# A change to a kernel

A Trainium2 kernel in raw Bass. Each change is traced through the code before it is run; then its result is given, and at the end why.

## The kernel

This version passes the check below. Parts that the changes do not touch are left out, as marked.

~~~python
from contextlib import ExitStack, contextmanager
import concourse.bass as bass
from concourse import mybir
F32 = mybir.dt.float32
BF16 = mybir.dt.bfloat16
F16 = mybir.dt.float16
I32 = mybir.dt.int32
U32 = mybir.dt.uint32
ALU = mybir.AluOpType
ACT = mybir.ActivationFunctionType
AX_X = mybir.AxisListType.X
RMAX = bass.bass_isa.ReduceOp.max
P = 128
EPS = 1e-5
CHUNK = 5
GT = 8
UP = 256.0
PARTS = ((0, 0), (0, 1), (1, 0))
SLOTS = 4
def held(eng, passed, sem, value):
    eng.wait_ge(sem, value)
    if not isinstance(value, int):
        eng.sem_inc(passed, 1)
class Chain:
    def __init__(self, eng, sem, passed):
        self.eng, self.sem, self.passed = eng, sem, passed
        self.base = 0
        self.n = 0
    def __call__(self, ins):
        ins.then_inc(self.sem, 1)
        self.n += 1
        held(self.eng, self.passed, self.sem, self.base + self.n)
    @contextmanager
    def loop(self, trips, per):
        start = self.n
        with self.eng.Fori(0, trips) as i:
            self.base, self.n = i * per + start, 0
            yield i
            assert self.n == per, (self.n, per)
        self.base, self.n = 0, start + trips * per
def gps_layer(nc, x, src, dst, gW, gb, ggamma, gbeta, wqkv, bqkv, ng, nb, wfc1, bfc1, wfc2, bfc2,
              Wr, br, lng, lnb, W1, b1, W2, b2, out):
    N, D = x.shape
    NE = src.shape[0]
    E, _, H = W1.shape
    HID = wfc1.shape[1]
    K = D // P
    KM = HID // P
    KH = H // P
    T = -(-N // P)
    LAST = N - (T - 1) * P
    NC = T // CHUNK
    G = -(-NE // (P * GT))
    EG = P * GT
    EL = NE - (G - 1) * EG
    EROW, EREM = EL // GT, EL % GT
    HI = 32
    PAD_DST = P * HI + P - 1
    TOPK = 2
    HD = 64
    SCALE = float(HD) ** -0.5
    W = TOPK * N // P + E
    WC = K * H + KH * D
    EARLY = 1
    assert T == NC * CHUNK and D == K * P and 2 * T + 2 == G and G % SLOTS == 0 and G // 2 == T + 1
    table = nc.dram_tensor("h_table", (T * P, D), F32).ap()
    slots = nc.dram_tensor("slot_rows", ((W + 1) * P, D), F32).ap()
    yrows = nc.dram_tensor("expert_rows", (W * P, D), F32).ap()
    with ExitStack() as ctx:
        ctx.enter_context(nc.allow_non_contiguous_dma("index lists of eight edges a partition"))
        def sb(name, shape, dt=F32):
            return ctx.enter_context(nc.sbuf_tensor(name, shape, dt))
        def sem(name):
            return ctx.enter_context(nc.semaphore(name))
# ... lines 75 to 78 left out
        def room(cols):
            a = cursor[0]
            cursor[0] += cols
            assert cursor[0] <= E * WC
            return wall[:, a:a + cols]
# ... lines 84 to 112 left out
        NV = 2 * K + KM + K + 2 * E * K + E * KH
# ... lines 114 to 124 left out
        iota_f = sb("iota_f", [P, P])
        iota_b = sb("iota_b", [P, P], BF16)
        iotap = sb("iotap", [P, 1])
        before = sb("before", [P, P])
        ones = sb("ones", [P, P])
        zeros = room(512)
# ... lines 131 to 172 left out
        r1 = sb("r1", [P, T])
        r2 = sb("r2", [P, T])
# ... lines 175 to 183 left out
        tl = sb("tl", [P, 4, E])
        tl_i = sb("tl_i", [P, E], I32)
        pos_i = sb("pos_i", [P, TOPK, T], I32)
        tile_f = sb("tile_f", [P, W + 1])
        tile_e = sb("tile_e", [P, W + 1], I32)
        acc_flat = acc[:, :, :].rearrange("p t d -> p (t d)")
        c2 = [0]
        def late(cols):
            a = c2[0]
            c2[0] += cols
            assert c2[0] <= (T + 1) * D
            return acc_flat[:, a:a + cols]
        xe = late(D)
        xeT_f = late(D)
        xeT = [late(D // 2).bitcast(F16) for _ in range(2)]
        b2t = late(2 * D).rearrange("p (s d) -> p s d", s=2)
        h_f = late(H)
        h_pair = [late(H // 2).bitcast(F16) for _ in range(2)]
        bcol = late(KH)
        ys = late(D)
        gcol = late(2 * K)
        y1 = wall[:, 0:T * D].rearrange("p (t d) -> p t d", t=T)
        y2 = wall[:, T * D:2 * T * D].rearrange("p (t d) -> p t d", t=T)
        bank = [ctx.enter_context(nc.psum_tensor(f"bank{i}", [P, 512], F32)) for i in range(8)]
        w1e = wall[:, :].rearrange("p (e c) -> p e c", e=E)
        wpair = wall[:, :].bitcast(F16).rearrange("p (n h) -> p n h", h=2)
        NFC = (K * HID + KM * D) // 1024
        CC = 1024
        split_hi = [x2T[:, 4 * b:4 * b + 4, :].rearrange("p u d -> p (u d)").bitcast(F16) for b in range(2)]
        passed = sem("passed")
# ... lines 214 to 223 left out
        slots_zeroed = sem("slots_zeroed")
# ... lines 225 to 288 left out
        rows_routed = sem("rows_routed")
        xe_in = sem("xe_in")
        bias_in = sem("bias_in")
# ... lines 292 to 298 left out
        xe_transposed = sem("xe_transposed")
        xeT_ready = sem("xeT_ready")
        up_done = sem("up_done")
        activated = sem("activated")
        hidden_hi = sem("hidden_hi")
        hidden_lo = sem("hidden_lo")
        down_done = sem("down_done")
        y_ready = sem("y_ready")
# ... lines 307 to 312 left out
        def _(sp):
            sp.wait_ge(cleared, 3)
            sp.dma_start(xn[:, 0:T - 1, :], x[0:(T - 1) * P, :].rearrange("(t p) d -> p t d", p=P)).then_inc(x_in, 16)
            sp.dma_start(xn[0:LAST, T - 1, :], x[(T - 1) * P:N, :]).then_inc(x_in, 16)
            for buf, vec in ((dst_i, dst), (src_i[:, :], src)):
                v = buf[:, 0:G * GT].rearrange("p (g j) -> p g j", j=GT)
                sp.dma_start(v[:, 0:G - 1, :], vec[0:(G - 1) * EG].rearrange("(g p j) -> p g j", p=P, j=GT)).then_inc(edges_in, 16)
                sp.dma_start(v[0:EROW, G - 1, :], vec[(G - 1) * EG:(G - 1) * EG + EROW * GT].rearrange("(p j) -> p j", j=GT)).then_inc(edges_in, 16)
                sp.dma_start(v[EROW:EROW + 1, G - 1, 0:EREM], vec[NE - EREM:NE].rearrange("(p j) -> p j", p=1)).then_inc(edges_in, 16)
            sp.dma_start(gW_s, gW.rearrange("(k p) n -> p k n", p=P)).then_inc(weights_in, 16)
            sp.dma_start(wqkv_s, wqkv.rearrange("(k p) n -> p k n", p=P)).then_inc(weights_in, 16)
            sp.dma_start(wfc1_s, wfc1.rearrange("(k p) n -> p k n", p=P)).then_inc(weights_in, 16)
            sp.dma_start(wfc2_s, wfc2.rearrange("(k p) n -> p k n", p=P)).then_inc(weights_in, 16)
            sp.dma_start(wr_s[:, :, :], Wr.rearrange("(k p) n -> p k n", p=P)).then_inc(weights_in, 16)
            def load_expert(e, done):
                sp.dma_start(w1e[:, e, 0:K * H].rearrange("p (k n) -> p k n", k=K),
                             W1[e].rearrange("(k p) n -> p k n", p=P)).then_inc(done, 16)
                sp.dma_start(w1e[:, e, K * H:WC].rearrange("p (k n) -> p k n", k=KH),
                             W2[e].rearrange("(k p) n -> p k n", p=P)).then_inc(done, 16)
            for e in range(EARLY):
                load_expert(e, early_in)
            sp.wait_ge(consts, 1)
            sp.dma_start(slots.rearrange("(w p) d -> p w d", p=P),
                         zeros[:, 0:D].unsqueeze(1).to_broadcast([P, W + 1, D])).then_inc(slots_zeroed, 16)
            for c in range(NC):
                sp.wait_ge(table_ready, c + 1)
                sp.dma_start(table[c * CHUNK * P:(c + 1) * CHUNK * P, :].rearrange("(t p) d -> p t d", p=P),
                             acc[:, c * CHUNK:(c + 1) * CHUNK, :]).then_inc(table_stored, 16)
            sp.dma_start(xtile[:, 0, :], x[0:P, :]).then_inc(xtile_in, 16)
            with sp.Fori(0, T - 2) as t:
                held(sp, passed, xtile_in, 16 * t + 16)
                held(sp, passed, mix_added, t + 1)
                sp.dma_start(xtile[:, (t + 1) % 2, :], x[bass.ds((t + 1) * P, P), :]).then_inc(xtile_in, 16)
            sp.wait_ge(xtile_in, 16 * (T - 1))
            sp.wait_ge(mix_added, T - 1)
            sp.dma_start(xtile[0:LAST, (T - 1) % 2, :], x[(T - 1) * P:N, :]).then_inc(xtile_in, 16)
            sp.wait_ge(aggregated, 1)
            sp.wait_ge(mix_added, T + 1)
            sp.wait_ge(idx_ready, G + 1)
            sp.wait_ge(slots_zeroed, 16)
            for e in range(EARLY, E):
                load_expert(e, late_in)
            sp.wait_ge(rows_routed, 16 * TOPK * T)
            sp.sem_inc(xe_transposed, 1)
            with sp.Fori(0, W) as w:
                held(sp, passed, xe_transposed, w + 1)
                sp.dma_start(xe, slots[bass.ts(w, P), :]).then_inc(xe_in, 16)
                e = sp.value_load(tile_e[0:1, bass.ds(w, 1)], min_val=0, max_val=E - 1)
                held(sp, passed, y_ready, w + 1)
                sp.dma_start(b2t[:, w % 2, :], b2[e, :].partition_broadcast(P)).then_inc(bias_in, 16)
            sp.wait_ge(xe_transposed, W + 1)
            sp.dma_start(xe, slots[W * P:(W + 1) * P, :]).then_inc(xe_in, 16)
            for c in range(NC):
                a = c * CHUNK
                n = CHUNK if c < NC - 1 else CHUNK - 1
                sp.wait_ge(out_ready, c + 1)
                sp.dma_start(out[a * P:(a + n) * P, :].rearrange("(t p) d -> p t d", p=P), xn[:, a:a + n, :]).then_inc(out_stored, 16)
            sp.dma_start(out[(T - 1) * P:N, :], xn[0:LAST, T - 1, :]).then_inc(out_stored, 16)
            sp.wait_ge(out_stored, 16 * (NC + 1))
        @block.gpsimd
        def _(pool):
# ... lines 374 to 379 left out
            g.memset(acc[:, T, :], 0.0).then_inc(cleared, 1)
            pool.wait_ge(extremes, 1)
            g.partition_all_reduce(gall[:, :, :].rearrange("p a g -> p (a g)"), gm[:, :, :].rearrange("p a g -> p (a g)"), P, RMAX).then_inc(extremes_all, 1)
            pool.sem_inc(halves_summed, 2 * SLOTS)
            pool.wait_ge(edges_in, 96)
            g.tensor_copy(idx_s[0][:, :], src_i[:, 0:GT]).then_inc(idx_ready, 1)
            pool.wait_ge(table_stored, 16 * NC)
            def gather(g_, slot, turn_before):
                held(pool, passed, halves_summed, 2 * g_ + 2)
                held(pool, passed, idx_ready, g_ + 1)
                for j in range(GT):
                    g.indirect_dma_start(ring[:, slot * GT + j, :], None, table,
                                         bass.IndirectOffsetOnAxis(ap=idx_s[slot][:, j:j + 1].bitcast(U32), axis=0)).then_inc(gathered[slot], 16)
                    if j == GT // 2 - 1:
                        if turn_before is not None:
                            held(pool, passed, gathered[slot - 1], turn_before * (16 * GT))
                            pool.sem_inc(groups_ready, 1)
                        g.tensor_copy(idx_s[(slot + 1) % SLOTS][:, :], src_i[:, bass.ds((g_ + 1) * GT, GT)]).then_inc(idx_ready, 1)
            gather(0, 0, None)
            TURNS = (G - 1) // SLOTS
# ... lines 400 to 402 left out
            for g_ in range(SLOTS * TURNS + 1, G):
                gather(g_, g_ % SLOTS, TURNS + 1)
            pool.wait_ge(gathered[(G - 1) % SLOTS], G // SLOTS * (16 * GT))
            pool.sem_inc(groups_ready, 1)
            pool.wait_ge(windows_known, 1)
            wide = pool.value_load(wide_i[0:1, 0:1], min_val=0, max_val=1)
            with pool.If(wide):
                pool.wait_ge(groups_added, G + 1)
                g.dma_start(acc[:, 0:T, :], table.rearrange("(t p) d -> p t d", p=P)).then_inc(wide_reloaded, 16)
                pool.wait_ge(idx_ready, G + 1)
                pool.sem_inc(wide_summed, 1)
                with pool.Fori(0, G) as q:
                    held(pool, passed, wide_summed, q * T + 1)
                    g.tensor_copy(idx_s[0][:, :], src_i[:, bass.ds(q * GT, GT)]).then_inc(wide_idx, 1)
                    held(pool, passed, wide_idx, q + 1)
                    for j in range(GT):
                        g.indirect_dma_start(ring[:, j, :], None, table,
                                             bass.IndirectOffsetOnAxis(ap=idx_s[0][:, j:j + 1].bitcast(U32), axis=0)).then_inc(wide_gathered, 16)
            pool.wait_ge(x3_ready, NC)
            pool.wait_ge(pos_ready, 1)
            pool.wait_ge(slots_zeroed, 16)
            for t in range(T):
                n = P if t < T - 1 else LAST
                for j in range(TOPK):
                    g.indirect_dma_start(slots, bass.IndirectOffsetOnAxis(ap=pos_i[0:n, j, t:t + 1].bitcast(U32), axis=0),
                                         acc[0:n, t, :], None).then_inc(rows_routed, 16)
            with pool.Fori(0, W) as w:
                held(pool, passed, y_ready, w + (TOPK + 1))
                g.dma_start(yrows[bass.ts(w, P), :], ys).then_inc(y_stored, 16)
            pool.wait_ge(y_stored, 16 * W)
            for t in range(T):
                n = P if t < T - 1 else LAST
                for j, y in enumerate((y1, y2)):
                    g.indirect_dma_start(y[0:n, t, :], None, yrows,
                                         bass.IndirectOffsetOnAxis(ap=pos_i[0:n, j, t:t + 1].bitcast(U32), axis=0)).then_inc(picked[t // CHUNK], 16)
        @block.scalar
        def _(act):
# ... lines 440 to 442 left out
            for r, mat in ((VLG, lng), (VLB, lnb)):
                act.dma_start(vrow[r:r + E * K, :], mat.rearrange("e (k p) -> (e k) p", p=P)).then_inc(vrows_in, 16)
            act.dma_start(vrow[VB1:VB1 + E * KH, :], b1.rearrange("e (k p) -> (e k) p", p=P)).then_inc(vrows_in, 16)
            act.dma_start(bqkv_s[0:1, :], bqkv.unsqueeze(0)).then_inc(rows_in, 16)
            act.dma_start(bfc2_s[0:1, :], bfc2.unsqueeze(0)).then_inc(rows_in, 16)
            act.dma_start(br_s[:, :], br.unsqueeze(0)).then_inc(rows_in, 16)
            for buf, vec in ((gb_b, gb), (gg_b, ggamma), (gbe_b, gbeta)):
                act.dma_start(buf[:, :], vec.partition_broadcast(P)).then_inc(bcast_in, 16)
            act.wait_ge(vcol_ps, 1)
            s.activation(vcol[:, :], bank[7][:, 0:NV], ACT.Copy).then_inc(vcol_ok, 1)
            act.wait_ge(wT_ps, 1)
            s.activation(gWT, bank[6][:, :].rearrange("p (k n) -> p k n", k=K), ACT.Copy).then_inc(wT_ok, 1)
            act.wait_ge(wT_ps, 2)
            s.activation(wqT, bank[7][:, :].rearrange("p (k n) -> p k n", k=K), ACT.Copy).then_inc(wT_ok, 1)
            for c in range(NC):
                act.wait_ge(var_ready, c + 1)
# ... lines 459 to 462 left out
            for c in range(NFC):
                a = slice(c * CC, (c + 1) * CC)
                if c:
                    act.wait_ge(fc_split, c)
                s.activation(wfc_hi[0], wfc[:, a], ACT.Copy, scale=UP).then_inc(fc_hi, 1)
                act.wait_ge(fc_lo, c + 1)
                s.activation(wfc_pair[:, a, 0], wfc_hi[0], ACT.Copy).then_inc(fc_split, 1)
            act.sem_inc(xs_used, 1)
            with act.Fori(0, T) as t:
                held(act, passed, xs_used, t + 1)
                s.activation(xs, xn[:, t, :], ACT.Copy).then_inc(xs_ready, 1)
                held(act, passed, xT_ps, t + 1)
                s.activation(xT_s, bank[2][:, 0:D].rearrange("p (k n) -> p k n", k=K), ACT.Copy).then_inc(xT_ready, 1)
                held(act, passed, h_ps, t + 1)
                s.activation(acc[:, t, :], bank[4][:, 0:D], ACT.Copy).then_inc(h_ready, 1)
# ... lines 478 to 499 left out
            def mixer_activate(t):
                held(act, passed, fc1_ps, t + 1)
                held(act, passed, fc1_lo, t + 1)
                for m in range(KM):
                    ins = s.activation(h1_f[:, m * P:(m + 1) * P], bank[2 + m // 4][:, m % 4 * P:(m % 4 + 1) * P], ACT.Gelu,
                                       bias=vcol[:, VF1 + m:VF1 + m + 1], scale=1.0 / UP)
                ins.then_inc(fc1_act, 1)
                held(act, passed, fc1_act, t + 1)
            mixer_activate(0)
            s.activation(h1[0], h1_f, ACT.Copy).then_inc(fc1_hi, 1)
            with act.Fori(0, T - 1) as i:
                mixer_activate(i + 1)
                held(act, passed, fc2_ps, i + 1)
                s.activation(h1[0], h1_f, ACT.Copy).then_inc(fc1_hi, 1)
            act.wait_ge(var_ready, NC + 3)
            s.activation(std[:, :], var[:, :], ACT.Sqrt).then_inc(std_ready, 1)
            for c in range(NC):
# ... lines 517 to 538 left out
                act.wait_ge(lg_ps, c + 1)
                s.activation(lg[:, a, :], bank[4][:, 0:CHUNK * E].rearrange("p (t e) -> p t e", t=CHUNK), ACT.Copy).then_inc(lg_ready, 1)
            act.wait_ge(rt_dve, 1)
            s.activation(pr[:, :, :], lg[:, :, :], ACT.Exp).then_inc(rt_act, 1)
# ... lines 543 to 545 left out
            with act.Fori(0, E * WC // CC // 2) as i:
                for b in range(2):
                    c = 2 * i + b
                    s.activation(split_hi[b], wall[:, bass.ts(c, CC)], ACT.Copy, scale=UP).then_inc(split_cast, 1)
                for b in range(2):
                    c = 2 * i + b
                    held(act, passed, split_low, c + 2)
                    s.activation(wpair[:, bass.ts(c, CC), 0], split_hi[b], ACT.Copy).then_inc(weights_split, 1)
                held(act, passed, weights_split, 2 * i + 2)
            b1_cols = vcol[:, VB1:VB1 + E * KH].rearrange("p (e k) -> p e k", k=KH)
            act.wait_ge(rows_routed, 16 * TOPK * T)
            act.sem_inc(hidden_lo, 1)
            def activate(w):
                e = act.value_load(tile_e[0:1, bass.ds(w, 1)], min_val=0, max_val=E - 1)
                s.activation(bcol, b1_cols[:, e, :], ACT.Copy).then_inc(act_step, 1)
                held(act, passed, act_step, w + 1)
                held(act, passed, up_done, w + 1)
                held(act, passed, hidden_lo, w + 1)
                for m in range(KH):
                    ins = s.activation(h_f[:, m * P:(m + 1) * P], bank[m // 4][:, m % 4 * P:(m % 4 + 1) * P], ACT.Gelu,
                                       bias=bcol[:, m:m + 1], scale=1.0 / UP)
                ins.then_inc(activated, 1)
                held(act, passed, activated, w + 1)
            activate(0)
            s.activation(h_pair[0], h_f, ACT.Copy).then_inc(hidden_hi, 1)
            with act.Fori(0, W - 1) as i:
                activate(i + 1)
                held(act, passed, down_done, i + 1)
                s.activation(h_pair[0], h_f, ACT.Copy).then_inc(hidden_hi, 1)
        @block.tensor
        def _(pe):
            t_ = nc.tensor
            mm = t_.matmul
            def blocks(bk, n=K):
                return bank[bk][:, 0:n * P].rearrange("p (k n) -> p k n", k=n)
# ... lines 581 to 597 left out
            def histogram(b):
                for h in range(2):
                    held(pe, passed, onehot_made, 2 * b + h + 1)
                    for j in range(GT):
                        ins = mm(bank[1][:, HI:2 * HI], hot_lo[h][:, j, :], hot_hi[h][:, j, :], start=False, stop=False, skip_group_check=True)
                    ins.then_inc(onehot_used, 1)
# ... lines 604 to 657 left out
            def group(g):
                held(pe, passed, groups_ready, g + 1)
                held(pe, passed, groups_added, g + 1)
                half = GT // 2
                for h in range(2):
                    held(pe, passed, hot_ready, 2 * g + h + 1)
                    for j in range(half):
                        ins = mm(bank[0][:, 0:D], hot[h][:, j, :], ring[:, g % SLOTS * GT + (h * half + j), :],
                                 start=(h == 0 and j == 0), stop=(h == 1 and j == half - 1))
                    ins.then_inc(halves_summed, 1)
# ... lines 668 to 684 left out
            def mixer_up(t):
                held(pe, passed, hn_ready, t + 1)
                for k in range(K):
                    ins = t_.transpose(bank[4][:, k * P:(k + 1) * P], hn_s[:, k * P:(k + 1) * P], ident[:, :])
                ins.then_inc(hnT_ps, 1)
            def mixer_hidden(t):
                held(pe, passed, hnT_ready, t + 1)
                if not isinstance(t, int) or t > 0:
                    held(pe, passed, fc1_act, t)
                for m in range(KM):
                    n = 0
                    for k in range(K):
                        for wh, xh in PARTS:
                            n += 1
                            ins = mm(bank[2 + m // 4][:, m % 4 * P:(m % 4 + 1) * P], fc1_pair[:, k, m * P:(m + 1) * P, wh],
                                     hnT[xh][:, k * P:(k + 1) * P], start=(n == 1), stop=(n == K * len(PARTS)))
                ins.then_inc(fc1_ps, 1)
            def mixer_down(t):
                held(pe, passed, fc1_lo, t + 2)
                held(pe, passed, mix_added, t + 1)
                for m in range(KM):
                    for wh, xh in PARTS:
                        mm(bank[5][:, 0:D], h1[xh][:, m * P:(m + 1) * P], fc2_pair[:, m, :, wh], start=(m == 0 and wh == 0 and xh == 0), stop=False)
                mm(bank[5][:, 0:D], ones[0:1, :], bfc2_s[0:1, :], start=False, stop=True).then_inc(fc2_ps, 1)
# ... lines 709 to 752 left out
            taken = tmpr.rearrange("p t e -> p (t e)")
            mm(bank[2][:, 0:T * E], before[:, :], taken, start=True, stop=True).then_inc(rt_pe, 1)
            mm(bank[3][:, 0:T * E], ones[:, :], taken, start=True, stop=True).then_inc(rt_pe, 1)
            def transpose_rows(w):
                held(pe, passed, xe_in, 16 * w + 16)
                for k in range(K):
                    ins = t_.transpose(bank[6][:, k * P:(k + 1) * P], xe[:, k * P:(k + 1) * P], ident[:, :])
                ins.then_inc(xe_transposed, 1)
            pairs = wpair.rearrange("p (e n) h -> p e n h", e=E)
            def up(w):
                e = pe.value_load(tile_e[0:1, bass.ds(w, 1)], min_val=0, max_val=E - 1)
                held(pe, passed, xeT_ready, w + 1)
                if not isinstance(w, int):
                    held(pe, passed, activated, w)
                for m in range(KH):
                    n = 0
                    for k in range(K):
                        for wh, xh in PARTS:
                            n += 1
                            c = k * H + m * P
                            ins = mm(bank[m // 4][:, m % 4 * P:(m % 4 + 1) * P], pairs[:, e, c:c + P, wh],
                                     xeT[xh][:, k * P:(k + 1) * P], start=(n == 1), stop=(n == K * len(PARTS)))
                ins.then_inc(up_done, 1)
            def down(w):
                e = pe.value_load(tile_e[0:1, bass.ds(w, 1)], min_val=0, max_val=E - 1)
                held(pe, passed, hidden_lo, w + 2)
                held(pe, passed, y_ready, w + TOPK)
                n = 0
                for m in range(KH):
                    for wh, xh in PARTS:
                        n += 1
                        c = K * H + m * D
                        ins = mm(bank[7][:, 0:D], h_pair[xh][:, m * P:(m + 1) * P], pairs[:, e, c:c + D, wh],
                                 start=(n == 1), stop=(n == KH * len(PARTS)))
                ins.then_inc(down_done, 1)
            pe.wait_ge(weights_split, E * WC // CC)
            transpose_rows(0)
            up(0)
            transpose_rows(1)
            with pe.Fori(0, W - 1) as i:
                up(i + 1)
                transpose_rows(i + 2)
                down(i)
            down(W - 1)
        @block.vector
        def _(dve):
            v = nc.vector
# ... lines 800 to 807 left out
            v.tensor_scalar(before[:, :], iota_f[:, :], iotap[:, :], None, ALU.is_gt)
            v.tensor_scalar(ident[:, :], iota_f[:, :], iotap[:, :], None, ALU.is_equal).then_inc(consts, 1)
            def statistics(n, inv_n=1.0 / D):
                me, ve, mo, vo = (st[:, 0:n, q] for q in (1, 2, 4, 5))
                v.tensor_tensor(small[:, 0, 0:n], me, mo, ALU.add)
                v.tensor_tensor(small[:, 1, 0:n], me, mo, ALU.subtract)
                step(v.tensor_tensor(small[:, 2, 0:n], ve, vo, ALU.add))
                v.tensor_scalar(mean[:, 0:n], small[:, 0, 0:n], 0.5, None, ALU.mult)
                v.scalar_tensor_tensor(small[:, 3, 0:n], small[:, 1, 0:n], 0.25, small[:, 1, 0:n], ALU.mult, ALU.mult)
                step(v.tensor_scalar(small[:, 2, 0:n], small[:, 2, 0:n], inv_n, EPS, ALU.mult, ALU.add))
                v.tensor_tensor(var[:, 0:n], small[:, 2, 0:n], small[:, 3, 0:n], ALU.add).then_inc(var_ready, 1)
            def normalise(dest, source, n):
                for u in range(n):
                    ins = v.tensor_scalar(dest[:, u, :], source[:, u, :], mean[:, u:u + 1], rstd[:, u:u + 1],
                                          ALU.subtract, ALU.mult)
                return ins
# ... lines 824 to 839 left out
            dve.wait_ge(rows_in, 48)
            v.tensor_scalar(bfc2_s[0:1, :], bfc2_s[0:1, :], UP, None, ALU.mult).then_inc(fc_bias, 1)
            dve.wait_ge(x_in, 32)
            for c in range(NC):
# ... lines 844 to 917 left out
            def window_hot(g, h):
                held(dve, passed, halves_summed, 2 * SLOTS + 2 * g + h - 1)
                v.tensor_tensor(hot[h], lo_f[:, g, h * (GT // 2):(h + 1) * (GT // 2)].unsqueeze(2).to_broadcast([P, GT // 2, P]),
                                iota_f[:, :].unsqueeze(1).to_broadcast([P, GT // 2, P]), ALU.is_equal).then_inc(hot_ready, 1)
            def window_hots(g):
                for h in range(2):
                    window_hot(g, h)
            def add_window(g):
                held(dve, passed, halves_summed, 2 * SLOTS + 2 * g + 2)
                held(dve, passed, groups_added, g + 1)
                b = dve.value_load(blk_i[0:1, bass.ds(g, 1)], min_val=0, max_val=T - 1)
                v.scalar_tensor_tensor(acc[:, b, :], bank[0][:, 0:D], mhi[:, bass.ds(g, 1)], acc[:, b, :], ALU.mult, ALU.add)
                v.scalar_tensor_tensor(acc[:, b + 1, :], bank[0][:, 0:D], mlo[:, bass.ds(g, 1)], acc[:, b + 1, :],
                                       ALU.mult, ALU.add).then_inc(groups_added, 1)
# ... lines 932 to 944 left out
            def normal_tile(t):
                v.tensor_scalar(hn_s, xn[:, t, :], mean[:, bass.ds(t, 1)], rstd[:, bass.ds(t, 1)], ALU.subtract, ALU.mult).then_inc(hn_ready, 1)
            def split_tile(t, last=False):
                held(dve, passed, hnT_ps, t + 1)
                for k in range(K):
                    ins = v.tensor_scalar(hnT_f[:, k * P:(k + 1) * P], bank[4][:, k * P:(k + 1) * P],
                                          vcol[:, VNG + k:VNG + k + 1], vcol[:, VNB + k:VNB + k + 1], ALU.mult, ALU.add)
                step(ins)
                step(v.tensor_copy(hnT[0], hnT_f))
                v.tensor_tensor(hnT[1], hnT_f, hnT[0], ALU.subtract).then_inc(hnT_ready, 1)
            def low_hidden(t):
                held(dve, passed, fc1_hi, t + 1)
                v.tensor_tensor(h1[1], h1_f, h1[0], ALU.subtract).then_inc(fc1_lo, 1)
            def add_mixer(t):
                held(dve, passed, fc2_ps, t + 1)
                step(v.scalar_tensor_tensor(xn[:, t, :], bank[5][:, 0:D], 1.0 / UP, xn[:, t, :], ALU.mult, ALU.add))
                held(dve, passed, xtile_in, 16 * t + 16)
                v.tensor_tensor(xn[:, t, :], xn[:, t, :], xtile[:, t % 2, :], ALU.add).then_inc(mix_added, 1)
# ... lines 963 to 1027 left out
            def graph_branch(c):
                tiles = range(c * CHUNK, (c + 1) * CHUNK)
                for t in tiles:
                    ins = v.scalar_tensor_tensor(acc[:, t, :], acc[:, t, :], mean[:, t:t + 1], gg_b[:, :], ALU.subtract, ALU.mult)
                step(ins)
                for t in tiles:
                    ins = v.scalar_tensor_tensor(acc[:, t, :], acc[:, t, :], rstd[:, t:t + 1], gbe_b[:, :], ALU.mult, ALU.add)
                step(ins)
                a = slice(c * CHUNK, (c + 1) * CHUNK)
                step(v.scalar_tensor_tensor(xn[:, a, :], acc[:, a, :], 0.0, xn[:, a, :], ALU.max, ALU.add))
# ... lines 1038 to 1050 left out
            def second_scales(c):
                a = slice(c * CHUNK, (c + 1) * CHUNK)
                dve.wait_ge(std_ready, NC + 4 + 2 * c)
                step(v.reciprocal(scale2[:, a], std[:, a]))
                v.scalar_tensor_tensor(bias2[:, a], mean2[:, a], -1.0, scale2[:, a], ALU.mult, ALU.mult)
                step(v.tensor_tensor(raw2[:, a], raw2[:, a], scale2[:, a], ALU.mult))
                step(v.tensor_tensor(raw2[:, a], raw2[:, a], scale2[:, a], ALU.mult))
                v.tensor_scalar(var_b[:, a], raw2[:, a], EPS, None, ALU.add).then_inc(var_ready, 1)
            def third_scales(c):
                a = slice(c * CHUNK, (c + 1) * CHUNK)
                dve.wait_ge(std_ready, NC + 5 + 2 * c)
                v.reciprocal(scale3[:, a], std_b[:, a]).then_inc(scale3_ready, 1)
# ... lines 1063 to 1073 left out
            def per_tile(a):
                return a[:, :].unsqueeze(2).to_broadcast([P, T, E])
            io8 = iota_f[:, 0:E].unsqueeze(1).to_broadcast([P, T, E])
            step(v.tensor_reduce(r1[:, :], lg[:, :, :], AX_X, ALU.max))
            v.tensor_tensor(lg[:, :, :], lg[:, :, :], per_tile(r1), ALU.subtract).then_inc(rt_dve, 1)
            dve.wait_ge(rt_act, 1)
            step(v.tensor_reduce(r1[:, :], pr[:, :, :], AX_X, ALU.add))
            step(v.reciprocal(r1[:, :], r1[:, :]))
            step(v.tensor_tensor(pr[:, :, :], pr[:, :, :], per_tile(r1), ALU.mult))
            def largest(mask, top):
                step(v.tensor_reduce(top[:, :], pr[:, :, :], AX_X, ALU.max))
                step(v.tensor_tensor(tmpr, pr[:, :, :], per_tile(top), ALU.is_lt))
                step(v.scalar_tensor_tensor(tmpr, tmpr, float(E), io8, ALU.mult, ALU.add))
                step(v.tensor_reduce(r2[:, :], tmpr, AX_X, ALU.min))
                step(v.tensor_tensor(mask[:, :, :], io8, per_tile(r2), ALU.is_equal))
# ... lines 1089 to 1115 left out
                step(v.tensor_tensor(m[:, :, :], m[:, :, :], pos, ALU.mult))
                step(v.tensor_reduce(r1[:, :], m[:, :, :], AX_X, ALU.add))
                step(v.tensor_copy(pos_i[:, j, :], r1[:, :]))
            step(v.tensor_scalar(tile_f[:, :], iota_f[:, 0:W + 1], tl[:, 3, 1:2], None, ALU.is_ge))
            for e in range(2, E):
                step(v.scalar_tensor_tensor(tile_f[:, :], iota_f[:, 0:W + 1], tl[:, 3, e:e + 1], tile_f[:, :], ALU.is_ge, ALU.add))
            v.tensor_copy(tile_e[:, :], tile_f[:, :]).then_inc(pos_ready, 1)
            dve.wait_ge(pos_ready, 1)
            with dve.Fori(0, E * WC // CC // 2) as i:
                for b in range(2):
                    c = 2 * i + b
                    held(dve, passed, split_cast, c + 1)
                    v.scalar_tensor_tensor(wpair[:, bass.ts(c, CC), 1], wall[:, bass.ts(c, CC)], UP, split_hi[b], ALU.mult, ALU.subtract).then_inc(split_low, 1)
            lg_cols = vcol[:, VLG:VLG + E * K].rearrange("p (e k) -> p e k", k=K)
            lb_cols = vcol[:, VLB:VLB + E * K].rearrange("p (e k) -> p e k", k=K)
            dve.wait_ge(rows_routed, 16 * TOPK * T)
            def expert_input(w):
                e = dve.value_load(tile_e[0:1, bass.ds(w, 1)], min_val=0, max_val=E - 1)
                v.tensor_copy(gcol[:, 0:K], lg_cols[:, e, :])
                step(v.tensor_copy(gcol[:, K:2 * K], lb_cols[:, e, :]))
                held(dve, passed, xe_transposed, w + 2)
                for dest in (xeT[0], xeT_f):
                    for q in range(K):
                        ins = v.tensor_scalar(dest[:, q * P:(q + 1) * P], bank[6][:, q * P:(q + 1) * P], gcol[:, q:q + 1],
                                              gcol[:, K + q:K + q + 1], ALU.mult, ALU.add)
                step(ins)
                v.tensor_tensor(xeT[1], xeT_f, xeT[0], ALU.subtract).then_inc(xeT_ready, 1)
            def low_part(w):
                held(dve, passed, hidden_hi, w + 1)
                v.tensor_tensor(h_pair[1], h_f, h_pair[0], ALU.subtract).then_inc(hidden_lo, 1)
            def finish_tile(w, first=False):
                held(dve, passed, down_done, w + 1)
                held(dve, passed, bias_in, 16 * w + 16)
                if not first:
                    held(dve, passed, y_stored, 16 * w)
                v.scalar_tensor_tensor(ys, bank[7][:, 0:D], 1.0 / UP, b2t[:, w % 2, :], ALU.mult, ALU.add).then_inc(y_ready, 1)
            dve.sem_inc(y_ready, TOPK)
            expert_input(0)
            expert_input(1)
            low_part(0)
            expert_input(2)
            finish_tile(0, True)
            low_part(1)
            with step.loop(W - 2, 2) as i:
                expert_input(i + 3)
                finish_tile(i + 1)
                low_part(i + 2)
            finish_tile(W - 1)
            for c in range(NC):
                a = slice(c * CHUNK, (c + 1) * CHUNK)
                dve.wait_ge(picked[c], 16 * TOPK * CHUNK)
                for y, wc in ((y1, w1c), (y2, w2c)):
                    v.tensor_tensor(y[:, a, :], y[:, a, :], wc[:, a].unsqueeze(2).to_broadcast([P, CHUNK, D]), ALU.mult)
                step(v.tensor_copy(r1[:, 0:1], r2[:, 0:1]))
                step(v.tensor_tensor(xn[:, a, :], xn[:, a, :], y1[:, a, :], ALU.add))
                v.tensor_tensor(xn[:, a, :], xn[:, a, :], y2[:, a, :], ALU.add).then_inc(out_ready, 1)
INS = ['x', 'src', 'dst', 'L0_gnn_W', 'L0_gnn_b', 'L0_gnn_gamma', 'L0_gnn_beta', 'L0_mix_w_qkv', 'L0_mix_b_qkv',
       'L0_mix_norm_g', 'L0_mix_norm_b', 'L0_mix_w_fc1', 'L0_mix_b_fc1', 'L0_mix_w_fc2', 'L0_mix_b_fc2',
       'L0_ffn_Wr', 'L0_ffn_br', 'L0_ffn_ln_g', 'L0_ffn_ln_b', 'L0_ffn_W1', 'L0_ffn_b1', 'L0_ffn_W2', 'L0_ffn_b2']
def kernel(**inputs):
# ... lines 1176 to 1180 left out
    for name in INS:
        a = np.ascontiguousarray(inputs[name])
        arrays[f"in_{name}"] = a
        args.append(nc.dram_tensor(f"in_{name}", a.shape, mybir.dt.from_np(a.dtype), kind="ExternalInput").ap())
    args.append(nc.dram_tensor("out_x", inputs["x"].shape, F32, kind="ExternalOutput").ap())
# ... lines 1186 to 1189 left out
~~~

## The check

Each version is built for the chip and then run in the instruction-level simulator with its race detector on. The run must end, and the outputs must be finite and agree with the reference within bounds. A version can fail by a data race, a semaphore race, a deadlock, NaN or inf, wrong values, a read of memory that it has not written, or a refusal by the build. The simulator fills memory that was never written with NaN and refuses most reads of bytes that still belong to an earlier tile.

## Change 1, to the kernel above

~~~diff
--- before.py
+++ after.py
@@ -16,6 +16,7 @@
 GT = 8
 UP = 256.0
 PARTS = ((0, 0), (0, 1), (1, 0))
+AHEAD = 2
 SLOTS = 4
 def held(eng, passed, sem, value):
     eng.wait_ge(sem, value)
@@ -64,7 +65,7 @@
     EARLY = 1
     assert T == NC * CHUNK and D == K * P and 2 * T + 2 == G and G % SLOTS == 0 and G // 2 == T + 1
     table = nc.dram_tensor("h_table", (T * P, D), F32).ap()
-    slots = nc.dram_tensor("slot_rows", ((W + 1) * P, D), F32).ap()
+    slots = nc.dram_tensor("slot_rows", (W * P, D), F32).ap()
     yrows = nc.dram_tensor("expert_rows", (W * P, D), F32).ap()
     with ExitStack() as ctx:
         ctx.enter_context(nc.allow_non_contiguous_dma("index lists of eight edges a partition"))
@@ -184,8 +185,8 @@
         tl = sb("tl", [P, 4, E])
         tl_i = sb("tl_i", [P, E], I32)
         pos_i = sb("pos_i", [P, TOPK, T], I32)
-        tile_f = sb("tile_f", [P, W + 1])
-        tile_e = sb("tile_e", [P, W + 1], I32)
+        tile_f = sb("tile_f", [P, W])
+        tile_e = sb("tile_e", [P, W], I32)
         acc_flat = acc[:, :, :].rearrange("p t d -> p (t d)")
         c2 = [0]
         def late(cols):
@@ -195,10 +196,10 @@
             return acc_flat[:, a:a + cols]
         xe = late(D)
         xeT_f = late(D)
-        xeT = [late(D // 2).bitcast(F16) for _ in range(2)]
+        xeT = [[late(D // 2).bitcast(F16) for _ in range(2)] for _ in range(2)]
         b2t = late(2 * D).rearrange("p (s d) -> p s d", s=2)
-        h_f = late(H)
-        h_pair = [late(H // 2).bitcast(F16) for _ in range(2)]
+        h_f = [late(H) for _ in range(2)]
+        h_pair = [[late(H // 2).bitcast(F16) for _ in range(2)] for _ in range(2)]
         bcol = late(KH)
         ys = late(D)
         gcol = late(2 * K)
@@ -333,7 +334,7 @@
                 load_expert(e, early_in)
             sp.wait_ge(consts, 1)
             sp.dma_start(slots.rearrange("(w p) d -> p w d", p=P),
-                         zeros[:, 0:D].unsqueeze(1).to_broadcast([P, W + 1, D])).then_inc(slots_zeroed, 16)
+                         zeros[:, 0:D].unsqueeze(1).to_broadcast([P, W, D])).then_inc(slots_zeroed, 16)
             for c in range(NC):
                 sp.wait_ge(table_ready, c + 1)
                 sp.dma_start(table[c * CHUNK * P:(c + 1) * CHUNK * P, :].rearrange("(t p) d -> p t d", p=P),
@@ -352,16 +353,22 @@
             sp.wait_ge(slots_zeroed, 16)
             for e in range(EARLY, E):
                 load_expert(e, late_in)
-            sp.wait_ge(rows_routed, 16 * TOPK * T)
-            sp.sem_inc(xe_transposed, 1)
-            with sp.Fori(0, W) as w:
-                held(sp, passed, xe_transposed, w + 1)
+            def load_rows(w):
                 sp.dma_start(xe, slots[bass.ts(w, P), :]).then_inc(xe_in, 16)
+            def load_bias(w):
                 e = sp.value_load(tile_e[0:1, bass.ds(w, 1)], min_val=0, max_val=E - 1)
                 held(sp, passed, y_ready, w + 1)
                 sp.dma_start(b2t[:, w % 2, :], b2[e, :].partition_broadcast(P)).then_inc(bias_in, 16)
-            sp.wait_ge(xe_transposed, W + 1)
-            sp.dma_start(xe, slots[W * P:(W + 1) * P, :]).then_inc(xe_in, 16)
+            sp.wait_ge(rows_routed, 16 * TOPK * T)
+            load_rows(0)
+            sp.wait_ge(xe_transposed, 1)
+            load_rows(1)
+            with sp.Fori(0, W - 2) as w:
+                held(sp, passed, xe_transposed, w + 2)
+                load_rows(w + 2)
+                load_bias(w)
+            load_bias(W - 2)
+            load_bias(W - 1)
             for c in range(NC):
                 a = c * CHUNK
                 n = CHUNK if c < NC - 1 else CHUNK - 1
@@ -427,7 +434,7 @@
                     g.indirect_dma_start(slots, bass.IndirectOffsetOnAxis(ap=pos_i[0:n, j, t:t + 1].bitcast(U32), axis=0),
                                          acc[0:n, t, :], None).then_inc(rows_routed, 16)
             with pool.Fori(0, W) as w:
-                held(pool, passed, y_ready, w + (TOPK + 1))
+                held(pool, passed, y_ready, w + (AHEAD + 1))
                 g.dma_start(yrows[bass.ts(w, P), :], ys).then_inc(y_stored, 16)
             pool.wait_ge(y_stored, 16 * W)
             for t in range(T):
@@ -554,24 +561,24 @@
                 held(act, passed, weights_split, 2 * i + 2)
             b1_cols = vcol[:, VB1:VB1 + E * KH].rearrange("p (e k) -> p e k", k=KH)
             act.wait_ge(rows_routed, 16 * TOPK * T)
-            act.sem_inc(hidden_lo, 1)
-            def activate(w):
+            def activate(w, a):
                 e = act.value_load(tile_e[0:1, bass.ds(w, 1)], min_val=0, max_val=E - 1)
                 s.activation(bcol, b1_cols[:, e, :], ACT.Copy).then_inc(act_step, 1)
                 held(act, passed, act_step, w + 1)
-                held(act, passed, up_done, w + 1)
+                held(act, passed, up_done, w + AHEAD + 1)
                 held(act, passed, hidden_lo, w + 1)
                 for m in range(KH):
-                    ins = s.activation(h_f[:, m * P:(m + 1) * P], bank[m // 4][:, m % 4 * P:(m % 4 + 1) * P], ACT.Gelu,
+                    ins = s.activation(h_f[a][:, m * P:(m + 1) * P], bank[2 * a + m // 4][:, m % 4 * P:(m % 4 + 1) * P], ACT.Gelu,
                                        bias=bcol[:, m:m + 1], scale=1.0 / UP)
                 ins.then_inc(activated, 1)
-                held(act, passed, activated, w + 1)
-            activate(0)
-            s.activation(h_pair[0], h_f, ACT.Copy).then_inc(hidden_hi, 1)
-            with act.Fori(0, W - 1) as i:
-                activate(i + 1)
-                held(act, passed, down_done, i + 1)
-                s.activation(h_pair[0], h_f, ACT.Copy).then_inc(hidden_hi, 1)
+                held(act, passed, activated, w + AHEAD + 1)
+                held(act, passed, down_done, w + 1)
+                s.activation(h_pair[a][0], h_f[a], ACT.Copy).then_inc(hidden_hi, 1)
+            for w in range(2):
+                activate(w, w)
+            with act.Fori(0, W // 2 - 1) as i:
+                for a in range(2):
+                    activate(2 * i + (2 + a), a)
         @block.tensor
         def _(pe):
             t_ = nc.tensor
@@ -755,45 +762,72 @@
             mm(bank[3][:, 0:T * E], ones[:, :], taken, start=True, stop=True).then_inc(rt_pe, 1)
             def transpose_rows(w):
                 held(pe, passed, xe_in, 16 * w + 16)
+                if not isinstance(w, int) or w:
+                    held(pe, passed, xeT_ready, w)
                 for k in range(K):
                     ins = t_.transpose(bank[6][:, k * P:(k + 1) * P], xe[:, k * P:(k + 1) * P], ident[:, :])
                 ins.then_inc(xe_transposed, 1)
             pairs = wpair.rearrange("p (e n) h -> p e n h", e=E)
-            def up(w):
-                e = pe.value_load(tile_e[0:1, bass.ds(w, 1)], min_val=0, max_val=E - 1)
-                held(pe, passed, xeT_ready, w + 1)
-                if not isinstance(w, int):
-                    held(pe, passed, activated, w)
+            def up_steps(w, a, e):
                 for m in range(KH):
                     n = 0
                     for k in range(K):
                         for wh, xh in PARTS:
                             n += 1
                             c = k * H + m * P
-                            ins = mm(bank[m // 4][:, m % 4 * P:(m % 4 + 1) * P], pairs[:, e, c:c + P, wh],
-                                     xeT[xh][:, k * P:(k + 1) * P], start=(n == 1), stop=(n == K * len(PARTS)))
-                ins.then_inc(up_done, 1)
-            def down(w):
-                e = pe.value_load(tile_e[0:1, bass.ds(w, 1)], min_val=0, max_val=E - 1)
-                held(pe, passed, hidden_lo, w + 2)
-                held(pe, passed, y_ready, w + TOPK)
+                            ins = mm(bank[2 * a + m // 4][:, m % 4 * P:(m % 4 + 1) * P], pairs[:, e, c:c + P, wh],
+                                     xeT[a][xh][:, k * P:(k + 1) * P], start=(n == 1), stop=(n == K * len(PARTS)))
+                            if m == KH - 1 and n == K * len(PARTS):
+                                ins.then_inc(up_done, 1)
+                            yield
+            def down_steps(w, a, e):
                 n = 0
                 for m in range(KH):
                     for wh, xh in PARTS:
                         n += 1
                         c = K * H + m * D
-                        ins = mm(bank[7][:, 0:D], h_pair[xh][:, m * P:(m + 1) * P], pairs[:, e, c:c + D, wh],
+                        ins = mm(bank[4 + a][:, 0:D], h_pair[a][xh][:, m * P:(m + 1) * P], pairs[:, e, c:c + D, wh],
                                  start=(n == 1), stop=(n == KH * len(PARTS)))
-                ins.then_inc(down_done, 1)
+                        if n == KH * len(PARTS):
+                            ins.then_inc(down_done, 1)
+                        yield
+            def expert_of(w):
+                return pe.value_load(tile_e[0:1, bass.ds(w, 1)], min_val=0, max_val=E - 1)
+            def hold_up(w):
+                held(pe, passed, xeT_ready, w + 1)
+                held(pe, passed, activated, w + 1)
+            def hold_down(w):
+                held(pe, passed, hidden_lo, w + AHEAD + 1)
+                held(pe, passed, y_ready, w + 1)
+            def up_and_down(w, a):
+                e_up, e_down = expert_of(w), expert_of(w - AHEAD)
+                hold_up(w)
+                hold_down(w - AHEAD)
+                down = down_steps(w - AHEAD, a, e_down)
+                for n, _ in enumerate(up_steps(w, a, e_up)):
+                    if n % 2:
+                        next(down)
+                for _ in down:
+                    pass
+            def alone(steps):
+                for _ in steps:
+                    pass
             pe.wait_ge(weights_split, E * WC // CC)
             transpose_rows(0)
-            up(0)
-            transpose_rows(1)
-            with pe.Fori(0, W - 1) as i:
-                up(i + 1)
-                transpose_rows(i + 2)
-                down(i)
-            down(W - 1)
+            for w in range(AHEAD):
+                transpose_rows(w + 1)
+                hold_up(w)
+                alone(up_steps(w, w, expert_of(w)))
+            with pe.Fori(0, W // 2 - 2) as i:
+                for a in range(2):
+                    transpose_rows(2 * i + (3 + a))
+                    up_and_down(2 * i + (2 + a), a)
+            transpose_rows(W - 1)
+            for w in range(W - 2, W):
+                up_and_down(w, w % 2)
+            for w in range(W - 2, W):
+                hold_down(w)
+                alone(down_steps(w, w % 2, expert_of(w)))
         @block.vector
         def _(dve):
             v = nc.vector
@@ -1116,9 +1150,9 @@
                 step(v.tensor_tensor(m[:, :, :], m[:, :, :], pos, ALU.mult))
                 step(v.tensor_reduce(r1[:, :], m[:, :, :], AX_X, ALU.add))
                 step(v.tensor_copy(pos_i[:, j, :], r1[:, :]))
-            step(v.tensor_scalar(tile_f[:, :], iota_f[:, 0:W + 1], tl[:, 3, 1:2], None, ALU.is_ge))
+            step(v.tensor_scalar(tile_f[:, :], iota_f[:, 0:W], tl[:, 3, 1:2], None, ALU.is_ge))
             for e in range(2, E):
-                step(v.scalar_tensor_tensor(tile_f[:, :], iota_f[:, 0:W + 1], tl[:, 3, e:e + 1], tile_f[:, :], ALU.is_ge, ALU.add))
+                step(v.scalar_tensor_tensor(tile_f[:, :], iota_f[:, 0:W], tl[:, 3, e:e + 1], tile_f[:, :], ALU.is_ge, ALU.add))
             v.tensor_copy(tile_e[:, :], tile_f[:, :]).then_inc(pos_ready, 1)
             dve.wait_ge(pos_ready, 1)
             with dve.Fori(0, E * WC // CC // 2) as i:
@@ -1129,44 +1163,58 @@
             lg_cols = vcol[:, VLG:VLG + E * K].rearrange("p (e k) -> p e k", k=K)
             lb_cols = vcol[:, VLB:VLB + E * K].rearrange("p (e k) -> p e k", k=K)
             dve.wait_ge(rows_routed, 16 * TOPK * T)
-            def expert_input(w):
+            def expert_input(w, a):
                 e = dve.value_load(tile_e[0:1, bass.ds(w, 1)], min_val=0, max_val=E - 1)
                 v.tensor_copy(gcol[:, 0:K], lg_cols[:, e, :])
                 step(v.tensor_copy(gcol[:, K:2 * K], lb_cols[:, e, :]))
-                held(dve, passed, xe_transposed, w + 2)
-                for dest in (xeT[0], xeT_f):
-                    for q in range(K):
-                        ins = v.tensor_scalar(dest[:, q * P:(q + 1) * P], bank[6][:, q * P:(q + 1) * P], gcol[:, q:q + 1],
-                                              gcol[:, K + q:K + q + 1], ALU.mult, ALU.add)
+                held(dve, passed, xe_transposed, w + 1)
+                held(dve, passed, up_done, w + 1)
+                for q in range(K):
+                    ins = v.tensor_scalar(xeT_f[:, q * P:(q + 1) * P], bank[6][:, q * P:(q + 1) * P], gcol[:, q:q + 1],
+                                          gcol[:, K + q:K + q + 1], ALU.mult, ALU.add)
                 step(ins)
-                v.tensor_tensor(xeT[1], xeT_f, xeT[0], ALU.subtract).then_inc(xeT_ready, 1)
-            def low_part(w):
+                step(v.tensor_copy(xeT[a][0], xeT_f))
+                v.tensor_tensor(xeT[a][1], xeT_f, xeT[a][0], ALU.subtract).then_inc(xeT_ready, 1)
+            def low_part(w, a):
                 held(dve, passed, hidden_hi, w + 1)
-                v.tensor_tensor(h_pair[1], h_f, h_pair[0], ALU.subtract).then_inc(hidden_lo, 1)
-            def finish_tile(w, first=False):
-                held(dve, passed, down_done, w + 1)
+                v.tensor_tensor(h_pair[a][1], h_f[a], h_pair[a][0], ALU.subtract).then_inc(hidden_lo, 1)
+            def finish_tile(w, a):
+                held(dve, passed, down_done, w + AHEAD + 1)
                 held(dve, passed, bias_in, 16 * w + 16)
-                if not first:
+                if not isinstance(w, int) or w:
                     held(dve, passed, y_stored, 16 * w)
-                v.scalar_tensor_tensor(ys, bank[7][:, 0:D], 1.0 / UP, b2t[:, w % 2, :], ALU.mult, ALU.add).then_inc(y_ready, 1)
-            dve.sem_inc(y_ready, TOPK)
-            expert_input(0)
-            expert_input(1)
-            low_part(0)
-            expert_input(2)
-            finish_tile(0, True)
-            low_part(1)
-            with step.loop(W - 2, 2) as i:
-                expert_input(i + 3)
-                finish_tile(i + 1)
-                low_part(i + 2)
-            finish_tile(W - 1)
+                v.scalar_tensor_tensor(ys, bank[4 + a][:, 0:D], 1.0 / UP, b2t[:, w % 2, :], ALU.mult, ALU.add).then_inc(y_ready, 1)
+            for free in (up_done, activated, hidden_lo, down_done, y_ready):
+                dve.sem_inc(free, AHEAD)
+            expert_input(0, 0)
+            expert_input(1, 1)
+            expert_input(2, 0)
+            low_part(0, 0)
+            expert_input(3, 1)
+            low_part(1, 1)
+            finish_tile(0, 0)
+            expert_input(4, 0)
+            low_part(2, 0)
+            with step.loop(W // 2 - 3, 6) as i:
+                for b in range(2):
+                    a = 1 - b
+                    finish_tile(2 * i + (1 + b), a)
+                    expert_input(2 * i + (5 + b), a)
+                    low_part(2 * i + (3 + b), a)
+            finish_tile(W - 5, 1)
+            expert_input(W - 1, 1)
+            low_part(W - 3, 1)
+            for w in range(W - 2, W):
+                finish_tile(w - 2, w % 2)
+                low_part(w, w % 2)
+            for w in range(W - 2, W):
+                finish_tile(w, w % 2)
             for c in range(NC):
                 a = slice(c * CHUNK, (c + 1) * CHUNK)
                 dve.wait_ge(picked[c], 16 * TOPK * CHUNK)
                 for y, wc in ((y1, w1c), (y2, w2c)):
-                    v.tensor_tensor(y[:, a, :], y[:, a, :], wc[:, a].unsqueeze(2).to_broadcast([P, CHUNK, D]), ALU.mult)
-                step(v.tensor_copy(r1[:, 0:1], r2[:, 0:1]))
+                    ins = v.tensor_tensor(y[:, a, :], y[:, a, :], wc[:, a].unsqueeze(2).to_broadcast([P, CHUNK, D]), ALU.mult)
+                step(ins)
                 step(v.tensor_tensor(xn[:, a, :], xn[:, a, :], y1[:, a, :], ALU.add))
                 v.tensor_tensor(xn[:, a, :], xn[:, a, :], y2[:, a, :], ALU.add).then_inc(out_ready, 1)
 INS = ['x', 'src', 'dst', 'L0_gnn_W', 'L0_gnn_b', 'L0_gnn_gamma', 'L0_gnn_beta', 'L0_mix_w_qkv', 'L0_mix_b_qkv',
~~~

### Trace

1. The hunks in order.
 - `AHEAD = 2` is new.
 - `slots`, `tile_f`, `tile_e` and the zeroing DMA drop the extra tile, from W+1 to W.
 - `xeT`, `h_f` and `h_pair` are doubled inside `acc_flat` through `late`.
 - SP: `load_rows`/`load_bias` replace the loop; the seed `sem_inc(xe_transposed, 1)` goes.
 - Pool: `y_ready` waits w+AHEAD+1, the same number as before.
 - ACT: `activate(w, a)` uses banks 2a and 2a+1; the `hidden_lo` seed goes.
 - PE: up and down are interleaved over banks 0-3 and 4-5, with the transpose in bank 6.
 - DVE: five semaphores are seeded by 2, `expert_input` is reordered, and the loop has per=6.
 - The last loop of DVE replaces a filler copy by `step(ins)`.

2. Sizes. `late` asserts against (T+1)·D. The mm output of `D` columns, K·P=D, and `wT` reshaped as 512 = K·(D) suggest K=2, D=256. N is not printed; T is a multiple of 5, and G=2T+2 with G%4==0 makes T odd. `bank[m // 4]` with 2a+m//4 ≤ 3 needs KH ≤ 8; the old code had banks 6 and 7 taken, and the transposition fits KH=4 or 8. With H=1024 (KH=8) the total is xe 256, xeT_f 256, xeT 512, b2t 512, h_f 2048, h_pair 2048, bcol 8, ys 256, gcol 4: 5900 columns. (T+1)·256 is 4096 at T=15 and 6656 at T=25. With H=512 the total is 3848, which fits T=15. The code offers checks: `assert c2[0] <= (T + 1) * D`, and `y2` ends at 2·T·D ≤ E·WC. H is not printed, so the sum cannot be formed; H=2D=512 fits T=15.

3. Does the late area overlap rows still being routed from `acc`? Scatter reads `acc[0:n, t, :]`; SP, ACT and DVE each wait `rows_routed, 16 * TOPK * T` before writing late areas. PE writes only PSUM. That closes it.

4. Parity. `range(W - 2, W)` with `w % 2`, `W // 2 - 1` and `W // 2 - 3` need W even. W = TOPK*N//P + E = 2N//128 + E. If W is odd, the loops would cover W-1 tiles and `up_and_down` would repeat or mismatch. N is unprinted. LAST<128 is indicated by separate handling. T=15 gives N between 1793 and 1920, and 2N/128 floored is 28 or 29 (30 at 1920). A round N such as 1800 gives 28; E=8 gives W=36, even. The ACT loop formerly covered any W, so parity rests on an unseen value; the DVE schedule with fixed parity calls (`expert_input(W - 1, 1)`) is written for even W.

5. Is the removed tile W ever needed? `transpose_rows(W - 1)` is the last; SP loads 0, 1, then w+2 up to W-1. The slot rows scatter inside W tiles. `iota_f[:, 0:W]` matches `tile_f`. Nothing else printed reads column W.

6. SP against PE on `xe`. `load_rows(1)` waits xe_transposed ≥ 1; `load_rows(w+2)` waits w+2, that is transposes 0..w+1 done. The transposes' `xe_in` wait is 16w+16, one DMA in flight at a time, since the next load follows the previous transpose, which followed the full count. Each is clean.

7. Bank 6. Transpose w waits `xeT_ready, w`, i.e. `expert_input(w-1)` finished. The final subtract increments it, after `step(ins)` waited for the PSUM readers. `expert_input(w)` waits xe_transposed ≥ w+1. Both directions are held.

8. `xeT[a]` and `xeT_f`. `expert_input(w)` waits `up_done, w+1`; with the seed 2 this means w-1 real ups, so ups 0..w-2 are finished and `xeT[a]`, last read by up(w-2), is free. `xeT_f` was last read by the subtract of w-1. Is that subtract waited for before `xeT_f` is rewritten? Its semaphore is `xeT_ready`, with no DVE wait. Transitively, `xe_transposed ≥ w+1` comes from PE transpose w, which waited `xeT_ready ≥ w`. That orders it. Also `gcol`: rewritten at the start of `expert_input(w)`, read by the tensor_scalars of w-1, which `step(ins)` covers for the last and its predecessors in order. The two `gcol` copies: only the second is stepped; the same queue is in order, with the first completing earlier, as before.

9. `hold_up(w)`: activated ≥ w+1 with seed 2, so w-1 activations: banks of w-2 are released. ACT's `activate(w)` waits `up_done ≥ w+3`, so up(w) is done. `h_f[a]`: `hidden_lo ≥ w+1` means low_part(w-2) is done. `h_pair[a][0]`: `down_done ≥ w+1` means down(w-2) is done. `h_pair[a][1]` written by low_part(w) follows `hidden_hi ≥ w+1`, which follows that same wait. `bcol`: rewritten for w+1 after `activated ≥ w+3`, so its readers are done.

10. Down(w): `hidden_lo ≥ w+3` means low_part(w) done; `y_ready ≥ w+1` means finish_tile(w-2) done, freeing bank 4+a. finish_tile(w) waits `down_done ≥ w+3`. The first ups and downs in banks 0-5 follow earlier users: were routing reads of banks 2, 3 and 4 done? `expert_input(0)` follows the DVE routing reads of banks 2 and 3 in its own order, and up waits xeT_ready. Bank 4's `lg` copy precedes `rt_dve`. Bank 5's mixer reads precede too. Closed.

11. Semaphore seeds. A plain `sem_inc(free, 2)` on DVE races with increments from other engines only if a real increment could come before the seed. up_done's first increment needs `xeT_ready ≥ 1`, set after the seeds. activated needs up_done 3; hidden_lo and y_ready are DVE's own. down_done needs hidden_lo. However waits: hold_up(0) wants activated ≥ 1, met only by the seed; `activate(0)` waits `hidden_lo ≥ 1` and `down_done ≥ 1`, likewise. `load_bias(0)` wants y_ready ≥ 1, the seed. `load_bias(1)` wants 2, also the seed; b2t is not yet used. `load_bias(2)` wants 3: finish_tile(0) done. A `sem_inc` by 2 passes 1 at once.

12. `bias_in` has possibly two DMAs in flight: bias 0 and bias 1, both released by the seed, on one semaphore. finish_tile(0) waits `bias_in ≥ 16`. The Trainium skill's DMA page warns that the second DMA's early increments can fill the first's count. Does anything separate them? In the loop, `load_bias(0)` is followed by `held(sp, xe_transposed, 3)`, `load_rows(3)`, then `load_bias(1)`. xe_transposed ≥ 3 says nothing about bias 0 landing. The old code: bias w waited y_ready ≥ w+1 with seed TOPK=2, so bias 0 and 1 were both released by the seed and separated only by xe_transposed. The pairing is identical: y_ready thresholds and the wait 16w+16 are unchanged. The printed version passed under the race detector with this.

13. That unchanged pattern needs its own look. In the old order, bias 1 followed transposes 0 and 1, again not bias 0's completion; so the detector saw the same structure of two outstanding increments and accepted it. The change leaves the relation as it was.

14. DVE order by hand for deadlock. expert_input(2) waits up_done ≥ 3 = up(0); transpose 2 in PE comes at `transpose_rows(w+1)` with w=1, before up(1), needs xeT_ready ≥ 2. PE: T0, T1 (xeT_ready 1), up0, T2 (xeT_ready 2), up1, T3 (xeT_ready 3), up2+down0, T4, up3+down1. DVE: E0, E1, E2 (up0, T2), low0, E3 (T3, up1), low1, finish0 (down0; needs low0, up2's E2 and activated ≥ 3: act0). E4 needs T4, up2. No cycle. Middle: finish1 needs down1, which with up3 needs E3 and act1; E5 needs T5 after up3/down1. low3 needs act3: hidden_lo ≥ 4 = low1, down_done ≥ 4 = down1. Fine.

15. Loop end with W=36: trips 15, i=14: finish 29, 30; expert 33, 34; low 31, 32. Then finish 31, expert 35, low 33, finish 32, low 34, finish 33, low 35, finish 34, 35. PE: loop 16 trips, ups 2..33, transposes 3..34, then T35, up 34/35, downs 34/35. finish31 = W-5, and low33 = W-3. All covered once. Steps per trip: each expert_input has three, two inputs give 6, as `step.loop(W // 2 - 3, 6)`.

16. Interleave: up has KH·K·3 matmuls, 24 for KH=4, down 12; `n % 2` gives 12 `next` calls, each before exhaustion: the generator yields 12 times, so no StopIteration. Groups live in different banks.

17. PE's registers: two `value_load`s per up_and_down, read before the holds; `tile_e` is ready by weights_split through pos_ready before the split. SP: rows_routed precedes.

18. `ys`: finish_tile(w) waits `y_stored, 16 * w`; Pool waits w+3. In the output loop, `step(ins)` now covers both multiplies and increments the step once; formerly the filler copy did. The first multiply (y1) is followed by the y2 multiply, whose completion is waited for; in-order completion on VectorE's strict FIFO covers y1.

19. fp16 `xeT[a][0]` is now a cast from `xeT_f` after a step, the same value as before. The riskiest new access is `xeT_f` rewritten by expert_input(w), closed by `held(pe, passed, xeT_ready, w)` through xe_transposed. Remaining doubts are the unseen W parity and the space in `acc_flat`. The forecast is a pass.

Verdict before the run: it passes the check (chance of passing: 81 in 100).

### Result

The version failed with a semaphore race.

~~~text
SemaphoreRace: DVE (I-6322) waits for semaphore $181 bias_in >= 864, which can be met by SP (I-185) (incremented it to 864) and also by SP (I-202) (incremented it to 880): on hardware the wait may pass after either.
~~~

## Trying a fix

Step 12 found it. DVE's 864 is the wait of `finish_tile(53)`; SP's I-185 is the looped `load_bias(53)`, I-202 the new separate `load_bias(W - 2)`, reaching 880, so W is 56. Each bias load must land before the next issues; a wait in `load_bias` also covers `load_bias(W - 1)`.

~~~diff
--- before.py
+++ after.py
@@ -360,4 +360,5 @@
                 held(sp, passed, y_ready, w + 1)
                 sp.dma_start(b2t[:, w % 2, :], b2[e, :].partition_broadcast(P)).then_inc(bias_in, 16)
+                held(sp, passed, bias_in, 16 * w + 16)
             sp.wait_ge(rows_routed, 16 * TOPK * T)
             load_rows(0)
~~~

Every increment of `bias_in` toward 16w+32 now follows the full 16w+16, so no later load can meet `finish_tile(w)`'s wait early. SP waits only on its own issued DMA, which depends on nothing later, so no cycle arises, and no wait of zero is made. W = 56 is even, which suits the loops. The remaining risk is a second race at the loop tails or wrong values that this stop hid. Chance of passing: 88 in 100.

The patched version passed the check.

The run confirms that the added wait in `load_bias` removes the reported race and that no other fault stops this version in the simulator; it was not run on a chip. The patch cures the fault at all three call sites. The try's "must land before the next issues" is stricter than the rule: a load ordered after the wait of `finish_tile` for the previous bias would be safe too. It gives up one overlap: SP now waits for bias w to land before it issues the next row load, which a wait placed before the bias DMA would have kept.

## Why change 1 failed

Where the waiting engine does not already know the counted increments to have landed, a wait for at least a count is safe against an equal DMA increment that it did not count only if that increment is ordered after the wait or after the increments that it counted. The Trainium skill's DMA page gives the reason: two DMAs in flight on one semaphore can fill each other's count.

By the same page a chip may add a `b2t` slot still partly stale (not run). The passing kernel had the same thresholds. What spared it in the check is likely that a row load followed each bias load on SP, and that DVE had waited, through `xe_transposed`, for that row load before it waited for the bias.

The trace in hindsight. Step 12 asked "Does anything separate them?", then closed with "The printed version passed under the race detector with this". Step 13 repeated that as "the detector saw the same structure". Both rest on an earlier pass instead of on an ordering line.

The structure was also not the same. The old loop issued every bias from one instruction, after a row load and an `xe_transposed` wait. The new tail, `load_bias(W - 2)` then `load_bias(W - 1)`, adds separate DMA instructions with neither in between. For `load_bias(W - 2)`, `y_ready` of at least W-1 less the seed of 2 proves finishes only through W-4, so neither the landing of bias W-3 nor the wait of `finish_tile(W - 3)` is ordered before it.

Step 13 also says that the old bias 1 followed transposes 0 and 1. `held(sp, passed, xe_transposed, w + 1)` at w=1, after SP's seed of 1, required transpose 0 only.

Step 15's W=36 was a guess; the message points to 56, also even, so its general pattern still covers the tiles, and the patched version passed with it.

To carry over. When several DMAs increment one semaphore, in a loop or peeled out of it, and a consumer waits for less than their total, subtract the seeds from the issuer's wait and ask whether it proves that the previous DMA landed or that the consumer's wait for it has passed; if it proves neither, and no other line does or shows the consumer that the previous DMA landed, the consumer's count is ambiguous, whatever an earlier version passed.
